# A change to a kernel

A Trainium2 kernel in Tile. Each change is traced through the code before it is run; then its result is given, and at the end why.

## The inputs

The reference program's inputs, by name, type and shape:

~~~text
x: float32 [3327, 256]
adj: float32 [3327, 3327]
L0_gnn_W: float32 [256, 256]
L0_gnn_b: float32 [256]
L0_ffn_Wg: float32 [8, 256]
L0_ffn_bg: float32 [8]
L0_ffn_W1: float32 [8, 1024, 256]
L0_ffn_b1: float32 [8, 1024]
L0_ffn_W2: float32 [8, 256, 1024]
L0_ffn_b2: float32 [8, 256]
L1_gnn_W_proj: float32 [256, 256]
L1_gnn_b_proj: float32 [256]
L1_gnn_W_gcn: float32 [256, 256]
L1_gnn_b_gcn: float32 [256]
L1_ffn_router_w: float32 [8, 256]
L1_ffn_w1: float32 [8, 256, 256]
L1_ffn_b1: float32 [8, 256]
L1_ffn_w2: float32 [8, 256, 256]
L1_ffn_b2: float32 [8, 256]
~~~

## The kernel

This version passes the check below. Parts that the changes do not touch are left out, as marked.

~~~python
from contextlib import ExitStack, nullcontext
from types import SimpleNamespace
import concourse.bass as bass
import concourse.tile as tile
from concourse import mybir
from concourse._compat import with_exitstack
from concourse.bass import ds, ts
from concourse.masks import make_identity
F32 = mybir.dt.float32
BF16 = mybir.dt.bfloat16
I32 = mybir.dt.int32
AF = mybir.ActivationFunctionType
ALU = mybir.AluOpType
AX = mybir.AxisListType
PSUM = bass.MemoryType.PSUM
SP = mybir.EngineType.SP
PE = mybir.EngineType.PE
DVE = mybir.EngineType.DVE
N = 3327
P = 128
NT = 26
NP = NT * P
D = 256
DC = D // P
E = 8
H = 1024
PW = 256
NPAN = NP // PW
NCHUNK = 2
CJ = NT // NCHUNK
RING = 6
PIECE = CJ * PW
TOPK = 700
GROUP = 32
TINY = 1e-30
EPS = 1e-5
K = 2
SB = 256
SG = SB // P
AWAY = 4 * SB
PAIRS_MAX = K * NP // SB
SINGLES = E
WT, ID = D, D + 1
RW = D + 2
SPARE = K * NP
EARLY_PANS = 8, 9
EARLY = 8
LATE_PAIRS = PAIRS_MAX - EARLY
LATE = LATE_PAIRS + SINGLES
YROWS = SPARE + (LATE + E) * SB
FIXED = (4, 6)
def late_order(fixed, spread):
    gap = LATE_PAIRS // fixed if spread else LATE_PAIRS + 1
    order = []
    for q in range(LATE_PAIRS):
        order.append(q)
        if (q + 1) % gap == 0 and (q + 1) // gap <= fixed:
            order.append(LATE_PAIRS + (q + 1) // gap - 1)
    return order + [q for q in range(LATE_PAIRS, LATE) if q not in order]
BEHIND = 5
BEGUN, FIRST_TILES, MORE_TILES = 12, 14, 22
WARM = 54
TIERS = 3
PLAN_ROOM = {
# ... lines 65 to 67 left out
HALF = CJ * P
PARTS = [(0, 4), (4, 3), (7, 3), (10, 3)]
SIDE = 2
UNITS = (
# ... lines 72 to 74 left out
BLK = {"wide": 2048, "xT": 512, "narrow": 512, "xT_arms": 512}
# ... lines 76 to 89 left out
def places_of(loads, ends, free):
    at = {}
    for i, q in enumerate(loads):
        at[q] = free[i] if i < RING else at[ends[i - RING]]
    return at, [at[q] for q in ends[len(loads) - RING :]]
LOADS, ENDS = zip(*(piece_orders(u, side) for u, side in zip(UNITS, (SIDE, 0))))
AT0, BLOCKS0 = places_of(LOADS[0], ENDS[0], list(range(RING)))
AT1, BLOCKS1 = places_of(LOADS[1], ENDS[1], [BLOCKS0[i] for i in (4, 5, 0, 1, 2, 3)])
FOURS = [(t, min(4, NT - t)) for t in range(0, NT, 4)]
# ... lines 99 to 123 left out
):
    nc = tc.nc
    const = ctx.enter_context(tc.tile_pool(name="const", bufs=1))
    state = ctx.enter_context(tc.tile_pool(name="state", bufs=1))
    work = ctx.enter_context(tc.tile_pool(name="work", bufs=3))
    dram = ctx.enter_context(tc.tile_pool(name="dram", bufs=1, space=bass.MemoryType.DRAM))
    psh = ctx.enter_context(tc.tile_pool(name="psh", bufs=2, space=PSUM))
    psy = ctx.enter_context(tc.tile_pool(name="psy", bufs=4, space=PSUM))
    pst = ctx.enter_context(tc.tile_pool(name="pst", bufs=2, space=PSUM))
    x = state.tile([P, NT, D], F32, name="x")
    s = state.tile([P, NT, D], F32, name="s")
    ring = [state.tile([P, PIECE], F32, name=f"ring{i}") for i in range(RING)]
    pad = state.tile([P, 4 * HALF], F32, name="pad")
    cum = state.tile([P, NT + 1, E], BF16, name="cum")
    piece_at = dict(AT0)
    def piece(pan, k):
        return ring[piece_at[pan, k]].rearrange("p (c w) -> p c w", w=PW)
# ... lines 141 to 145 left out
        at = sum(BLK[q] * (1 if q == "xT_arms" else 2) for q in blk_at)
        blk_at[name], blk_places[name] = 0, [at + i * n for i in range(1 if name == "xT_arms" else 2)]
    def blk(name, n):
        at = blk_places[name][blk_at[name] % len(blk_places[name])]
        blk_at[name] += 1
        return pad[:, at : at + n]
    proj_sb = const.tile([P, DC, D], F32, name="proj_sb")
    gates = []
    def turn_gate(w):
        g = dram.tile([E, D], F32, name=f"gate{len(gates)}")
        with nc.allow_non_contiguous_dma("a few thousand elements"):
            d = nc.sync.dma_start(out=g.rearrange("e d -> d e"), in_=w)
        gates.append(g)
        return d
    def load_tokens(t, n):
        nc.sync.dma_start(out=x[:, t : t + n, :], in_=x_in[:, t : t + n, :])
    def load_slice(pan, t, n):
        nc.sync.dma_start(out=piece(pan, 0)[:, t : t + n, :], in_=adjT[pan, 0, :, t : t + n, :])
# ... lines 164 to 172 left out
    ones_sq = const.tile([P, P], BF16, name="ones_sq")
    nc.gpsimd.memset(ones_sq, 1.0)
    warm = psy.tile([P, P], F32, name="ps_warm", tag="py")
    for _ in range(WARM):
        nc.tensor.matmul(warm, lhsT=ones_sq, rhs=ones_sq, start=True, stop=True)
    ident = const.tile([P, P], F32, name="ident")
    make_identity(nc, ident)
    ones = const.tile([P, 1], F32, name="ones")
    nc.gpsimd.memset(ones, 1.0)
    before = const.tile([P, P], BF16, name="before")
# ... lines 183 to 192 left out
    lower = const.tile([P, E, E], F32, name="lower")
    nc.gpsimd.memset(lower, 0.0)
    upto = const.tile([P, E, E], F32, name="upto")
# ... lines 196 to 200 left out
    which = const.tile([P, K, E], F32, name="which")
    for k in range(K):
        nc.gpsimd.memset(which[:, k, :], float(k))
    count_i = work.tile([P, LATE_PAIRS], I32, name="wide_i", bufs=1)
    nc.gpsimd.iota(count_i, pattern=[[1, LATE_PAIRS]], base=0, channel_multiplier=0)
    blocks = const.tile([P, LATE_PAIRS], F32, name="blocks")
    nc.gpsimd.tensor_copy(blocks, count_i)
    def counting(name, n, step):
        f = const.tile([P, n], F32, name=name)
        nc.gpsimd.tensor_scalar(f, blocks[:, 0:n], float(step), None, ALU.mult)
        return f
    starts = counting("starts", E, NP)
    slots = counting("slots", LATE_PAIRS, SB)
    slots1 = counting("slots1", SINGLES, P)
    rows = slots[:, 0 : NP // SB]
    ids_i = work.tile([P, NT, K], I32, name="wide_i", bufs=1)
    nc.gpsimd.iota(ids_i, pattern=[[K * P, NT], [1, K]], base=0, channel_multiplier=K)
    ids = const.tile([P, NT, K], F32, name="ids")
    nc.gpsimd.tensor_copy(ids, ids_i)
    spare_i = work.tile([P, LATE, SG], I32, name="wide_i", bufs=1)
    nc.gpsimd.iota(spare_i, pattern=[[SB, LATE], [P, SG]], base=SPARE, channel_multiplier=1)
    spare = const.tile([P, LATE, SG], F32, name="spare")
    nc.gpsimd.tensor_copy(spare, spare_i)
    slot_i = work.tile([P, SG], I32, name="wide_i", bufs=1)
    nc.gpsimd.iota(slot_i, pattern=[[P, SG]], base=-AWAY, channel_multiplier=1)
    slot = const.tile([P, SG], F32, name="slot")
    nc.gpsimd.tensor_copy(slot, slot_i)
    early_table = const.tile([P, 2, EARLY], I32, name="early_table")
    done = const.tile([P, E], F32, name="done")
    rows_written, early_rows, outputs, last_product, last_y = [], [], [], [], []
    after = mybir.DependencyInfo(mybir.DependencyClass.Sync, mybir.DependencyReason.DATA)
    def follow(later, earlier):
        for o in earlier:
            tc.add_manual_dep(later.ins, o.ins.name, after, reason="same rows of DRAM")
    def behind(instructions):
        if instructions and any(i is instructions[-1].ins for i in nc.cur_bb.bb.instructions):
            return tc.issue_after(instructions[-1].ins)
        return nullcontext()
    def by_feature(name, w, t=None):
        if t is None:
            t = const.tile([P, DC, w.shape[1]], F32, name=name)
        nc.gpsimd.dma_start(out=t, in_=w.rearrange("(c p) n -> p c n", p=P))
        return t
    def on_all_partitions(name, b):
        t = const.tile([P, b.shape[1]], F32, name=name)
        nc.gpsimd.dma_start(out=t, in_=b.partition_broadcast(P))
        return t
    def plain(name, a):
        t = const.tile(list(a.shape), F32, name=name)
        nc.gpsimd.dma_start(out=t, in_=a)
        return t
    gnn_b_sb = const.tile([P, D], F32, name="gnn_b_sb")
    f0_bg_sb = on_all_partitions("f0_bg_sb", f0_bg[0:1, :])
    gate = state.tile([P, E, D], F32, name="gate")
    def load_gate(g):
        nc.gpsimd.dma_start(
            out=gate.rearrange("p e d -> p (e d)"),
            in_=g.rearrange("e d -> (e d)").unsqueeze(0).partition_broadcast(P),
        )
    last_normalized = []
    def statistics(t0, n, kept=None):
        mv, guess = kept or (
            work.tile([P, n, 2], F32, name="ln_mv"), work.tile([P, n], I32, name="ln_guess")
        )
        for g in range(n):
            st = work.tile([P, 6], F32, name="ln_st")
            nc.vector.bn_stats(out=st, in_=x[:, t0 + g, :])
            nc.vector.bn_aggr(out=mv[:, g, :], in_=st)
        ve = work.tile([P, n], F32, name="ln_ve")
        nc.vector.tensor_scalar(ve, mv[:, :, 1], EPS, None, ALU.add)
        nw = work.tile([P, n], F32, name="ln_nw")
        half = nw.bitcast(I32)
        nc.vector.tensor_scalar(half, ve.bitcast(I32), 1, None, ALU.logical_shift_right)
        nc.vector.tensor_scalar(guess, half, -1.0, float(0x5F3759DF), ALU.mult, ALU.add)
        rs = guess.bitcast(F32)
        for _ in range(3):
            nc.vector.scalar_tensor_tensor(nw, rs, -0.5, rs, ALU.mult, ALU.mult)
            nc.vector.tensor_tensor(nw, nw, ve, ALU.mult)
            nc.vector.scalar_tensor_tensor(rs, nw, 1.5, rs, ALU.add, ALU.mult)
        return mv, rs
    def layernorm(t0, n, stats=None, at=0, xn=None):
        mv, rs = stats or statistics(t0, n)
        if xn is None:
            xn = work.tile([P, n, K, RW], F32, name="xn")
        for g in range(n):
            last_normalized[:] = [nc.vector.tensor_scalar(
                xn[:, g, 0, 0:D], x[:, t0 + g, :], mv[:, at + g, 0:1], rs[:, at + g : at + g + 1],
                ALU.subtract, ALU.mult,
            )]
        return xn
    def by_features(xn, n):
        return turned_tiles([xn[:, g, 0, :] for g in range(n)])
    def turned_tiles(tiles):
        n = len(tiles)
        xnT = work.tile([P, DC, n * P], F32, name="xnT", bufs=2)
        pt = pst.tile([P, DC, n * P], F32, name="pt", tag="pt")
        for g in range(n):
            for c in range(DC):
                nc.tensor.transpose(pt[:, c, ts(g, P)], tiles[g][:, ts(c, P)], ident)
        nc.scalar.copy(xnT, pt)
        return xnT
    def node_features(i, lhsT, w_sb):
        ps = psy.tile([P, D], F32, name="ps_s", tag="py")
        for c in range(DC):
            nc.tensor.matmul(
                ps, lhsT=lhsT[:, c, :], rhs=w_sb[:, c, :], start=(c == 0), stop=(c == DC - 1)
            )
        nc.scalar.copy(s[:, i, :], ps)
    def add_relu(x_tile, ps, b_sb):
        t = work.tile([P, D], F32, name="gnn_t", bufs=2)
        nc.vector.tensor_tensor(t, ps, b_sb, ALU.add)
        nc.vector.scalar_tensor_tensor(x_tile, t, 0.0, x_tile, ALU.max, ALU.add)
    def filtered(a):
        nc.vector.scalar_tensor_tensor(a, a, 0.0, a, ALU.max, ALU.mult)
        nc.scalar.activation(a, a, AF.Tanh)
    last_piece, output_loads = [], []
    waiting_pieces = []
    def expect(loads):
        waiting_pieces[:] = loads
    def load_pieces(n, prepare=None, earlier=()):
        for _ in range(min(n, len(waiting_pieces))):
            pan, k = waiting_pieces.pop(0)
            a = piece(pan, k)
            with behind(earlier):
                d = nc.sync.dma_start(out=a, in_=adjT[pan, k])
            last_piece[:] = [d]
            if prepare:
                prepare(pan, k, a)
    def aggregate(b_sb, prepare, after):
        load_pieces(RING - 2 * NCHUNK, prepare)
        for pan in range(NPAN):
            chunks = [piece(pan, k) for k in range(NCHUNK)]
            ps = [psy.tile([P, D], F32, name="ps_g", tag="py") for _ in range(PW // P)]
# ... lines 334 to 348 left out
    def half(k, h):
        return s[:, k * CJ : (k + 1) * CJ, ts(h, P)]
    def sum_features():
        b11, b12, b21, b22 = (half(k, h) for k in range(2) for h in range(2))
        t3, t2, t4, t1 = half_sums
        nc.vector.tensor_tensor(t1, b11, b12, ALU.subtract)
        nc.vector.scalar_tensor_tensor(t2, t1, -1.0, b22, ALU.mult, ALU.subtract)
        nc.vector.scalar_tensor_tensor(t4, t2, -1.0, b21, ALU.mult, ALU.subtract)
        nc.gpsimd.tensor_tensor(t3, b22, b12, ALU.subtract)
    def product(ps, b, a, first=True, hooks=()):
        hooks = dict(hooks)
        for c in range(CJ):
            nc.tensor.matmul(
                ps, lhsT=b[:, c, :], rhs=a[:, c, :], start=(first and c == 0),
                stop=(c == CJ - 1), skip_group_check=not first,
            )
            if c in hooks:
                hooks[c]()
    def add_pieces(engine, out, other):
        for lo, n in PARTS:
            part = slice(lo, lo + n)
            engine.tensor_tensor(out[:, part, :], out[:, part, :], other[:, part, :], ALU.add)
    def aggregate_first(b_sb, w, w_sb, begin, count, route, listed, freed):
        sums, waiting, copied, counts = {}, [], [], []
        units = UNITS[0]
        def start(pan):
            sums[pan] = [psy.tile([P, PW], F32, name="ps_g", tag="py") for _ in range(DC)]
        def add(pan, j):
            for c in range(DC):
                nc.tensor.matmul(
                    sums[pan][c],
                    lhsT=s[:, j, ts(c, P)],
                    rhs=piece(pan, j // CJ)[:, j % CJ, :],
                    start=(j == 0),
                    stop=(j == NT - 1),
                )
        def weigh(pan, g, it):
            ps = psh.tile([P, D], F32, name="ps_o", tag="ph")
            for c in range(DC):
                nc.tensor.matmul(
                    ps, lhsT=g[:, c, ts(it, P)], rhs=w_sb[:, c, :], start=(c == 0),
                    stop=(c == DC - 1),
                )
            add_relu(x[:, pan * (PW // P) + it, :], ps, b_sb)
        def finish():
            if not waiting:
                return
            todo = list(waiting)
            waiting.clear()
            for pan, g in todo:
                for it in range(PW // P):
                    weigh(pan, g, it)
            route([pan for pan, _ in todo])
        def finishing():
            todo = [(pan, g, it) for pan, g in waiting for it in range(PW // P)]
            pans = [pan for pan, _ in waiting]
            waiting.clear()
            hooks = {}
            for i, q in enumerate(todo):
                hooks[1 + i * 12 // len(todo)] = lambda q=q: weigh(*q)
            return hooks, pans
        def sums_of():
            return work.tile([P, DC, PW], F32, name="xnT", bufs=2)
        def copy(out, ps):
            copied.append(nc.scalar.copy(out, ps))
        def count_next():
            if counts:
                count(*counts.pop(0), copied)
        def loads(n):
            for _ in range(n):
                counts.extend(waiting_pieces[:1])
                load_pieces(1)
        def free(pan, k):
            if waiting_pieces:
                loads(1)
            else:
                freed(pan, k)
        def rest(pan, first, hooks=()):
            hooks = dict(hooks)
            for j in range(first, NT):
                add(pan, j)
                if j == first + BEHIND:
                    finish()
                if j in hooks:
                    hooks[j]()
            g = sums_of()
            for c in range(DC):
                copy(g[:, c, :], sums[pan][c])
            waiting.append((pan, g))
        def pair(p1, p2, ps_x, ps_q, ps_b, ps_z):
            a11, a12, a21, a22 = (piece(pan, k) for pan in (p1, p2) for k in range(NCHUNK))
            b11, b21, b22 = half(0, 0), half(1, 0), half(1, 1)
            t3, t2, t4, t1 = half_sums
            hooks, pans = finishing()
            product(ps_x, b11, a11, hooks=hooks)
            g1, g2 = sums_of(), sums_of()
            copy(g1[:, 0, :], ps_x)
            add_pieces(nc.vector, a11, a21)
            add_pieces(nc.gpsimd, a21, a22)
            count_next()
            route(pans)
            product(ps_q, t4, a22)
            copy(g2[:, 0, :], ps_q)
            add_pieces(nc.gpsimd, a22, a11)
            count_next()
            product(ps_b, b21, a12)
            add_pieces(nc.gpsimd, a12, a22)
            product(ps_z, t1, a21)
            copy(g2[:, 1, :], ps_z)
            free(p2, 0)
            product(ps_x, t2, a22, first=False)
            copy(g1[:, 1, :], ps_x)
            free(p2, 1)
            count_next()
            product(ps_z, b22, a12, first=False)
            free(p1, 1)
            count_next()
            product(ps_x, t3, a11, first=False, hooks={CJ - 4: listed})
            nc.vector.tensor_tensor(g1[:, 0, :], g1[:, 0, :], ps_b, ALU.add)
            nc.vector.tensor_tensor(g1[:, 1, :], g1[:, 1, :], ps_z, ALU.add)
            nc.vector.scalar_tensor_tensor(
                g2, g2, -1.0, ps_x.unsqueeze(1).to_broadcast([P, DC, PW]), ALU.mult, ALU.subtract
            )
            free(p1, 0)
            waiting.extend([(p1, g1), (p2, g2)])
        expect(LOADS[0][SIDE:])
        counts.extend(LOADS[0][:SIDE])
# ... lines 476 to 482 left out
        for pan in range(SIDE):
# ... lines 484 to 488 left out
        for _ in range(SIDE):
            count_next()
        for pan in range(SIDE):
            free(pan, 0)
        for pan in range(SIDE):
# ... lines 494 to 499 left out
        for _ in range(NCHUNK * SIDE):
            count_next()
        banks = [psy.tile([P, PW], F32, name="ps_g", tag="py") for _ in range(4)]
        for u in units[SIDE:-1]:
            begin(u[0])
            pair(*u, *banks)
            banks.append(banks.pop(0))
        sums[NPAN - 1] = banks[0:2]
        for _ in range(NCHUNK):
            count_next()
        rest(NPAN - 1, 0, {CJ: layer0.turn_first})
        return finish
    def rows_of(a, t0, n):
        return a[t0 * P : (t0 + n) * P, :].rearrange("(n p) d -> p n d", p=P)
    def scores(xns, n):
        sc = work.tile([P, n, E], F32, name="rt_sc", bufs=2)
        for g in range(n):
            xn = xns[g // 2][:, g % 2, 0, 0:D]
            for e in range(E):
                product = work.tile([P, D], F32, name="rt_product", bufs=1)
                nc.vector.scalar_tensor_tensor(
                    product, xn, 1.0, gate[:, e, :], ALU.mult, ALU.mult,
                    accum_out=sc[:, g, e : e + 1],
                )
        return sc
    def scores_by_product(xnT, n, w_sb):
        pg = pst.tile([P, n, E], F32, name="pg", tag="pt")
        for g in range(n):
            for c in range(DC):
                nc.tensor.matmul(
                    pg[:, g, :],
                    lhsT=xnT[:, c, ts(g, P)],
                    rhs=w_sb[:, c, :],
                    start=(c == 0),
                    stop=(c == DC - 1),
                )
        sc = work.tile([P, n, E], F32, name="rt_sc", bufs=2)
        nc.vector.tensor_copy(sc, pg)
        return sc
    def top_two(sc, n):
        mine = sc.unsqueeze(3).to_broadcast([P, n, E, E])
        others = sc.unsqueeze(2).to_broadcast([P, n, E, E])
        gt = work.tile([P, n, E, E], F32, name="rt_gt", bufs=1)
        eq = work.tile([P, n, E, E], F32, name="rt_eq", bufs=1)
        nc.vector.tensor_tensor(gt, others, mine, ALU.is_gt)
        nc.vector.tensor_tensor(eq, others, mine, ALU.is_equal)
        nc.vector.tensor_tensor(
            eq, eq, lower.unsqueeze(1).to_broadcast([P, n, E, E]), ALU.mult
        )
        nc.vector.tensor_tensor(gt, gt, eq, ALU.add)
        rank = work.tile([P, n, E], F32, name="rt_rank", bufs=2)
        nc.vector.tensor_reduce(rank, gt, AX.X, ALU.add)
        both = work.tile([P, n, E], BF16, name="rt_both", bufs=2)
        nc.vector.tensor_scalar(both, rank, float(K), None, ALU.is_lt)
        sel = work.tile([P, n, K, E], F32, name="rt_sel", bufs=2)
        nc.vector.tensor_tensor(
            sel,
            rank.unsqueeze(2).to_broadcast([P, n, K, E]),
            which.unsqueeze(1).to_broadcast([P, n, K, E]),
            ALU.is_equal,
        )
        return sel, chosen(sel, sc, n), both
    def chosen(sel, values, n):
        m = work.tile([P, n, K, E], F32, name="rt_m", bufs=2)
        nc.vector.tensor_tensor(
            m, sel, values.unsqueeze(2).to_broadcast([P, n, K, E]), ALU.mult
        )
        v = work.tile([P, n, K], F32, name="rt_v", bufs=2)
        nc.vector.tensor_reduce(v, m, AX.X, ALU.add)
        return v
    def weights(sc, n, bias=None):
        if bias is not None:
            nc.vector.tensor_tensor(sc, sc, bias.unsqueeze(1).to_broadcast([P, n, E]), ALU.add)
        sel, top, both = top_two(sc, n)
        d = work.tile([P, n], F32, name="rt_d", bufs=2)
        nc.vector.tensor_tensor(d, top[:, :, 1], top[:, :, 0], ALU.subtract)
        nc.scalar.activation(d, d, AF.Exp)
        w = work.tile([P, n, K], F32, name="rt_w", bufs=2)
        nc.vector.tensor_scalar(w[:, :, 0], d, 1.0, None, ALU.add)
        nc.vector.reciprocal(w[:, :, 0], w[:, :, 0])
        nc.vector.tensor_tensor(w[:, :, 1], w[:, :, 0], d, ALU.mult)
        return sel, both, w
    def normalized(t, n):
        stats = statistics(t, n)
        return [layernorm(t + at, 2, stats, at) for at in range(0, n, 2)]
    routed = []
    def list_waiting():
        while routed:
            list_tokens(*routed.pop(0))
    def list_tokens(xns, sel, both, w, t0, n, xlist, group):
        for i, xn in enumerate(xns):
            at = 2 * i
            nc.gpsimd.tensor_copy(xn[:, :, 1, 0:D], xn[:, :, 0, 0:D])
            nc.gpsimd.tensor_copy(xn[:, :, :, WT], w[:, at : at + 2, :])
            nc.gpsimd.tensor_copy(xn[:, :, :, ID], ids[:, t0 + at : t0 + at + 2, :])
        pr = pst.tile([P, n, E], F32, name="pr", tag="pt")
# ... lines 596 to 600 left out
        row = work.tile([P, n, E], F32, name="rt_row", bufs=2)
# ... lines 602 to 604 left out
        idx = work.tile([P, n * K], I32, name="rt_idx", bufs=2)
# ... lines 606 to 613 left out
    def scatter(a, index, rows_, group):
        d = nc.gpsimd.indirect_dma_start(
            out=a[:, :],
            out_offset=bass.IndirectOffsetOnAxis(ap=index, axis=0),
            in_=rows_,
            in_offset=None,
        )
        tc.declare_no_dep(d.ins, group=group, reason="all have rows of their own")
        tc.add_to_no_dep_group(group, d.ins)
        return d
    def tokens(routed, name="pl_cnt"):
        pc = pst.tile([P, E], F32, name="pc", tag="pt")
        nc.tensor.matmul(pc, lhsT=ones_sq, rhs=cum[:, routed, :], start=True, stop=True)
        cnt = work.tile([P, E], F32, name=name, bufs=1)
        nc.vector.tensor_copy(cnt, pc)
        return cnt
    room = []
    def temporary(name, *dims):
        if not room:
            t = work.tile([P, *dims], F32, name=name, bufs=1)
            return t
        free, places = room
        n = 1
        for d in dims:
            n *= d
        at = places.setdefault(name, sum(PLAN_ROOM[q] for q in places))
        assert n <= PLAN_ROOM[name]
        t = free[:, at : at + n]
        return t.rearrange("p (a b) -> p a b", b=dims[1]) if len(dims) == 2 else t
    def parts_of(cnt, less, name):
        nr = rows.shape[1]
        lim = work.tile([P, E], F32, name="pl_lim", bufs=1)
        nc.vector.tensor_scalar(lim, cnt, float(-less), None, ALU.add)
        more = work.tile([P, E, nr], F32, name="pl_more", bufs=1)
# ... lines 648 to 653 left out
        nb = work.tile([P, E], F32, name=name, bufs=1)
        nc.vector.tensor_reduce(nb, more, AX.X, ALU.add)
        return nb
    def by_tier(a):
        return a.rearrange("p (r e) -> p r e", e=E)
    def steps(nb, n):
        nv = nb.shape[1]
        tiers = nv // E
        ee = work.tile([P, tiers, E, E], F32, name="pl_ee", bufs=1)
# ... lines 663 to 669 left out
        end = work.tile([P, nv], F32, name="pl_end", bufs=1)
# ... lines 671 to 683 left out
    def in_tiers(nb, base, tiers):
        nbt = work.tile([P, tiers * E], F32, name="pl_nbt", bufs=1)
        baset = work.tile([P, tiers * E], F32, name="pl_baset", bufs=1)
        of = [slice(r * E, (r + 1) * E) for r in range(tiers)]
# ... lines 688 to 702 left out
    def ids_and_leads(v, nb, base, size):
        nv = nb.shape[1]
        nc.vector.memset(v, 1.0)
        for r in range(E, nv, E):
            nc.vector.memset(v[:, 0, r - 1 : r], float(1 - E))
        lead = v[:, 1, 0 : nv - 1]
        nc.vector.scalar_tensor_tensor(
            lead, nb[:, 0 : nv - 1], float(size), base[:, 0 : nv - 1], ALU.mult, ALU.add
        )
        nc.vector.tensor_tensor(lead, lead, base[:, 1:nv], ALU.subtract)
    def taken(out, nb, end, room):
        nc.vector.tensor_tensor(out, nb, end, ALU.subtract)
        nc.vector.tensor_scalar(out, out, float(room), 0.0, ALU.add, ALU.max)
        nc.vector.tensor_tensor(out, out, nb, ALU.min)
    def sums_before(past, v, n, m):
        nv = v.shape[2]
        sums = work.tile([P, m, n], F32, name="pl_sums", bufs=1)
        for q in range(m):
            tmp = temporary("pl_tmp", n, nv)
            nc.vector.tensor_tensor(
                tmp, past, v[:, q, :].unsqueeze(1).to_broadcast([P, n, nv]), ALU.mult
            )
            nc.vector.tensor_reduce(sums[:, q, :], tmp, AX.X, ALU.add)
        return sums
    def plan_early(pans):
# ... lines 728 to 731 left out
        v = work.tile([P, 3, 2 * E], F32, name="pl_v", bufs=1)
        ids_and_leads(v, nb2, base2, SB)
        sums = sums_before(past, v, EARLY, 2)
        row = work.tile([P, EARLY], F32, name="pl_row", bufs=1)
# ... lines 736 to 740 left out
        took2 = work.tile([P, 2 * E], F32, name="pl_took2", bufs=1)
        taken(took2, nb2, end, EARLY)
        nc.vector.tensor_tensor(done, took2[:, 0:E], took2[:, E:], ALU.add)
    def plan(place=None):
# ... lines 745 to 759 left out
        took3 = work.tile([P, TIERS * E], F32, name="pl_took3", bufs=1)
        taken(took3, nbt, end, LATE_PAIRS)
        took = work.tile([P, E], F32, name="pl_took", bufs=1)
# ... lines 763 to 765 left out
        base = work.tile([P, E], F32, name="pl_base", bufs=1)
# ... lines 767 to 771 left out
        singles_f = work.tile([P, 1], F32, name="pl_singles_f", bufs=1)
# ... lines 773 to 775 left out
    def usual(covered, small, tier=None):
        most = work.tile([P, 1], F32, name="pl_most", bufs=1)
        ok = work.tile([P, 1], F32, name="pl_ok", bufs=1)
        for i, (tiles, rows_) in enumerate(covered):
# ... lines 780 to 793 left out
        flag = work.tile([P, 1], I32, name="pl_flag", bufs=1)
        nc.vector.tensor_copy(flag, ok)
        return nc.values_load(flag[0:1, 0:1], min_val=0, max_val=1)
    def places(cnt, nb, base, size, starts_, n, at, table, own, aside):
        nv = nb.shape[1]
        end, past = steps(nb, n)
        last = work.tile([P, nv], F32, name="pl_last", bufs=1)
# ... lines 801 to 808 left out
        v = work.tile([P, 3, nv], F32, name="pl_v", bufs=1)
# ... lines 810 to 814 left out
        row = work.tile([P, n], F32, name="pl_row", bufs=1)
# ... lines 816 to 818 left out
        first = work.tile([P, n], F32, name="pl_first", bufs=1)
# ... lines 820 to 826 left out
        used = work.tile([P, n], F32, name="pl_used", bufs=1)
# ... lines 828 to 842 left out
    def experts(xlist, ys, group, fixed, n_hidden, func, w1T, b1, w2T, b2, copy, order_of_places, kept=None):
# ... lines 844 to 849 left out
        at = 0
# ... lines 851 to 860 left out
        def expert(t, late, engines):
            table, col = late[0] if t >= EARLY else early_table, col_of(t)
            if known and t >= EARLY:
                if col < known[0]:
                    return col % E
                if known[1] and engines != [SP]:
                    return known[1][col - known[0]]
            return nc.values_load(table[0:1, 0, col : col + 1], engines=engines, min_val=0, max_val=E - 1)
        def know(n):
            known[:] = [n, None]
        def know_rest(late):
            _, known[1] = nc.values_load_multi_w_load_instructions(
                late[0][0:1, 0, known[0] : LATE_PAIRS + fixed], engines=[PE, DVE], min_val=0,
                max_val=E - 1,
            )
        def col_of(t):
            return t if t < EARLY else order[t - EARLY]
        def groups_of(t):
            return SG if t < EARLY or order[t - EARLY] < LATE_PAIRS else 1
        def load(late):
            with behind([b[0] for b in loaded[-1:]]):
                load_one(late)
# ... lines 883 to 887 left out
            def view(name):
                q, at, n = where[name]
                return ring[order_of_places[(base + q) % RING]][:, at : at + n]
# ... lines 891 to 925 left out
        def turned(xb, n, place=None):
            pt = psh.tile([P, DC, n * P], F32, name="ptb", tag="ph")
            for g in range(n):
                for c in range(DC):
                    nc.tensor.transpose(pt[:, c, ts(g, P)], xb[:, g, ts(c, P)], ident)
            xT = blk("xT", DC * SB) if place is None else place
            xT = xT.rearrange("p (c b) -> p c b", c=DC)
            xT = xT[:, :, 0 : n * P]
            copy(xT, pt)
            return xT
        def first(xT, w1, bb1, n):
            hT = blk("narrow" if kept else "wide", hc_n * SB)
            hT = hT.rearrange("p (c b) -> p c b", b=SB)[:, :, 0 : n * P]
            for hc in range(hc_n):
                ps = psh.tile([P, n * P], F32, name="ps_h", tag="ph")
# ... lines 941 to 950 left out
        def second(t, late, hT):
            _, xb, _, _, w2, bb2 = loaded[t]
            col, n = col_of(t), groups_of(t)
            index = work.tile([P, SG], I32, name="index", bufs=6)[:, 0:n]
# ... lines 955 to 975 left out
            for g in range(n):
                ps = psy.tile([P, D], F32, name="ps_y", tag="py")
# ... lines 978 to 993 left out
        def turn_first():
            ready[0] = turned(loaded[0][1], groups_of(0))
# ... lines 996 to 1010 left out
        def steps_to(late, stop):
            while len(started) < stop:
                step(late, max(stop, always))
        def rest(late):
            steps_to(late, always)
            n_singles = nc.values_load(late[3][0:1, 0:1], min_val=0, max_val=SINGLES)
            with tc.If(n_singles > fixed):
                steps_to(late, total)
        def tiers_done():
            return EARLY + order.index(E - 1) + 1
        def state():
            several.clear()
            return list(started), list(loaded), dict(ready), list(outputs)
        def back_to(old):
            several.clear()
            started[:], loaded[:], outputs[:] = old[0], old[1], old[3]
            known.clear()
            ready.clear()
            ready.update(old[2])
# ... lines 1030 to 1033 left out
        )
    def load_outputs(yt, ys, t0, n, written, group=None):
        d = nc.sync.dma_start(
            out=yt,
            in_=ys[t0 * P * K : (t0 + n) * P * K, :].rearrange(
                "(n p k) d -> p n (k d)", p=P, k=K
            ),
        )
        follow(d, written)
        if group:
            tc.add_to_no_dep_group(group, d.ins)
        output_loads.append(d)
    def add_loaded(yt, t0, n):
        x_t = x[:, t0 : t0 + n, :]
        for k in range(K):
            nc.vector.tensor_tensor(x_t, x_t, yt[:, :, k * D : (k + 1) * D], ALU.add)
    def add_outputs(yt, ys, t0, n):
        load_outputs(yt, ys, t0, n, outputs)
        add_loaded(yt, t0, n)
    xlist0 = dram.tile([E * NP, RW], F32, name="xlist0")
    xlist1 = dram.tile([E * NP, RW], F32, name="xlist1")
    ys0 = dram.tile([YROWS, D], F32, name="ys0")
    ys1 = dram.tile([YROWS, D], F32, name="ys1")
    positive = const.tile([P, NPAN, PW // GROUP, NCHUNK], F32, name="positive")
    below = const.tile([P, 1], F32, name="below")
    nc.gpsimd.memset(below, -TINY)
    nc.gpsimd.memset(cum[:, 0, :], 0.0)
    def fill(*lists):
        with tc.issue_after(last_piece[0].ins):
            room_ = work.tile([P, DC, 2 * P], F32, name="h2T", bufs=2).rearrange("p c n -> p (c n)")
# ... lines 1064 to 1076 left out
            for xlist in lists:
                for e in range(E):
                    first = xlist[e * NP : e * NP + SB, :].rearrange("(g p) d -> p g d", p=P)
                    nc.sync.dma_start(out=first[:, :, 0:ID], in_=zeros)
                    with nc.allow_non_contiguous_dma("two elements of a partition"):
                        nc.sync.dma_start(
                            out=first[:, :, ID : ID + 1], in_=rows_f[:, e, :].unsqueeze(2)
                        )
    last_shift = []
    for t0, n0 in [(0, 2), (2, 2), (4, 4), (8, 4), (12, 6), (18, 8)]:
        if t0 >= 12:
            layernorm(t0, n0, xn=s[:, t0 : t0 + n0, :].unsqueeze(2))
            continue
        with behind(last_shift):
            mv, rs = statistics(t0, n0)
            shift = work.tile([P, n0], F32, name="ln_shift")
            last_shift[:] = [nc.vector.scalar_tensor_tensor(
                shift, mv[:, :, 0], -1.0, rs, ALU.mult, ALU.mult
            )]
        for g in range(n0):
            nc.scalar.activation(
                s[:, t0 + g, :], x[:, t0 + g, :], AF.Identity, bias=shift[:, g : g + 1],
                scale=rs[:, g : g + 1],
            )
    g1_wg_sb = const.tile([P, DC, D], F32, name="g1_wg_sb")
    f1_r_sb = const.tile([P, DC, E], F32, name="f1_r_sb")
    f1_b1_sb = const.tile(list(f1_b1.shape), F32, name="f1_b1_sb")
    g1_bp_sb = const.tile(list(g1_bp.shape), F32, name="g1_bp_sb")
# ... lines 1105 to 1110 left out
    ]:
        follow(nc.gpsimd.dma_start(out=t, in_=w), last_normalized)
    def count(pan, k, copied):
        for i in range(PW // GROUP):
            sign = work.tile([P, CJ, GROUP], BF16, name="sign", bufs=1)
            with behind(copied):
                nc.scalar.activation(
                    sign, piece(pan, k)[:, :, ts(i, GROUP)], AF.Sign, bias=below,
                    accum_out=positive[:, pan, i, k : k + 1],
                )
    layer0 = experts(
        xlist0, ys0, "0", FIXED[0], H, AF.Relu, f0_w1T, f0_b1, f0_w2T, f0_b2,
        nc.vector.tensor_copy, BLOCKS0,
    )
    def tiles_of(pans):
        return pans[0] * (PW // P), len(pans) * (PW // P)
    def route0(pans):
        if pans[0] == 0:
            load_gate(gates[0])
        if pans[-1] == NPAN - 1:
            list_waiting()
        t, n = tiles_of(pans)
        xns = normalized(t, n)
        routed.append((xns, *weights(scores(xns, n), n, f0_bg_sb), t, n, xlist0, "0"))
    def listed0():
        last = routed[-1][4] + routed[-1][5]
        list_waiting()
        if last == EARLY_PANS[0] * (PW // P):
            plan_early(EARLY_PANS[0])
    freed = []
    def freed0(pan, k):
        freed.append((pan, k))
        if len(freed) % NCHUNK == 0:
            layer0.load(None)
    def begin(pan):
        if pan in (1, 4):
            fill(xlist0 if pan == 1 else xlist1)
# ... lines 1148 to 1150 left out
    with tc.issue_after(last_product[0].ins):
        list_waiting()
    load_gate(gates[1])
    by_feature(None, g1_wp, proj_sb)
    nc.gpsimd.dma_start(out=gnn_b_sb, in_=g1_bg[0:1, :].partition_broadcast(P))
    ng = NPAN * PW // GROUP
    pc = pst.tile([1, ng * NCHUNK], F32, name="pcr", tag="pt")
# ... lines 1158 to 1160 left out
    sums = const.tile([1, ng], F32, name="most_sums")
    nc.vector.tensor_reduce(sums, pc.rearrange("o (n k) -> o n k", k=NCHUNK), AX.X, ALU.add)
    most_all = const.tile([1, 1], F32, name="most_all")
# ... lines 1164 to 1167 left out
    most_int = const.tile([1, 1], I32, name="most_int")
# ... lines 1169 to 1174 left out
    at = BEGUN * K * D
# ... lines 1176 to 1181 left out
    begun_stats = (
        const.tile([P, BEGUN, 2], F32, name="begun_mv"), const.tile([P, BEGUN], I32, name="begun_rs")
# ... lines 1184 to 1189 left out
    def add_begun():
        for b in begun:
            add_loaded(*b)
# ... lines 1193 to 1197 left out
        for i, (t0, n0) in enumerate(FOURS):
# ... lines 1199 to 1212 left out
    def second_features(t, xnT):
        n = 2
        h2T = work.tile([P, DC, n * P], F32, name="h2T", bufs=2)
        for oc in range(DC):
            ps = psh.tile([P, n * P], F32, name="ps_p", tag="ph")
# ... lines 1218 to 1229 left out
    def between():
        normal.clear()
        second.clear()
        waiting = []
        for pair in turned_pairs():
            waiting.append(pair)
            if len(waiting) > 1:
                second_features(*waiting.pop(0))
# ... lines 1238 to 1243 left out
        for pan in range(ahead):
            n_loads = len(begun) + (NCHUNK if pan == 0 else 0)
            load_pieces(NCHUNK, filter_behind, output_loads[0:n_loads])
    def filter_chunk(pan, k, a):
        with behind(normal if pan == ahead else ()):
            nc.vector.tensor_scalar(a, a, 0.0, None, ALU.max)
        nc.scalar.activation(a, a, AF.Square)
        nc.scalar.activation(a, a, AF.Tanh)
    def filter_behind(pan, k, a):
        first = pan == 0 and k == 0
        with tc.issue_after(normal[-2 if first else -1].ins):
            nc.vector.tensor_scalar(a, a, 0.0, None, ALU.max)
        with tc.issue_after(second[-3 if first else -2].ins):
            for q in range(4):
                part = a.rearrange("p c w -> p (c w)")[:, ts(q, PIECE // 4)]
                nc.scalar.activation(part, part, AF.Square)
                nc.scalar.activation(part, part, AF.Tanh)
    w2_all = in_s[:, 0 : E * DC * D].rearrange("p (e c d) -> p e c d", e=E, c=DC)
    def new_layer1():
        return experts(
            xlist1, ys1, "1", FIXED[1], D, AF.Gelu, f1_w1, f1_b1, f1_w2, f1_b2,
            nc.scalar.copy, BLOCKS1, kept=(EARLY // 2, w2_all, gate, f1_b1_sb),
        )
    def after1(layer1, pan):
        t, n = tiles_of([pan])
        list_waiting()
        xns = normalized(t, n)
        sc = scores(xns, n) if pan < NPAN - 1 else scores_by_product(by_features(xns[0], n), n, f1_r_sb)
# ... lines 1272 to 1276 left out
        if NPAN - 3 <= pan < NPAN - 1:
            for _ in range(NCHUNK):
                layer1.load(None)
    def panels1(layer1, turn=False):
        def after(pan):
            if pan < NPAN - 1:
                after1(layer1, pan)
                if turn and pan == NPAN - 2:
                    layer1.turn_first()
            else:
                list_waiting()
        return after
    def first_blocks(layer1):
# ... lines 1290 to 1299 left out
        with tc.issue_after(last_product[0].ins):
            list_waiting()
        return plan()
    def finish(groups):
        for i, (t, n) in enumerate(groups):
            yt = ring[i % RING][:, 0 : n * K * D].rearrange("p (n d) -> p n d", n=n)
            add_outputs(yt, ys1, t, n)
            nc.scalar.dma_start(out=rows_of(out, t, n), in_=x[:, t : t + n, :])
    with tc.If(first_usual > 0) as arms:
# ... lines 1309 to 1332 left out
        with tc.If(second_usual > 0) as inner:
            layer1.know(2 * E)
            waiting, asked, added, k = [], [], [], 0
            while len(layer1.started) < layer1.always:
# ... lines 1337 to 1343 left out
                with behind(last_y):
                    if asked and asked[0][2] + 1 < at <= layer1.always - FIXED[1]:
                        yt, tiles, _ = asked.pop(0)
                        add_loaded(yt, *tiles)
                        added.append(tiles)
                if waiting and at > waiting[0][1] + (1 if k < FIRST_TILES // 2 else 2):
                    tiles, _, written = waiting.pop(0)
                    yt = ring[k % RING][:, PIECE - 2 * K * D :].rearrange("p (n d) -> p n d", n=2)
                    load_outputs(yt, ys1, *tiles, written, "read1")
                    asked.append((yt, tiles, at))
                    k += 1
                if at in (EARLY + E, EARLY + 2 * E):
                    tiles = range(0, FIRST_TILES, 2) if at == EARLY + E else range(FIRST_TILES, MORE_TILES, 2)
                    waiting.extend(((t, 2), at, list(outputs)) for t in tiles)
            assert not (waiting or added)
            left = []
            for i, t in enumerate(range(MORE_TILES, NT)):
# ... lines 1361 to 1372 left out
    with arms.Else():
# ... lines 1374 to 1384 left out
        with tc.If(most_reg > TOPK) as many:
            with tc.tile_pool(name="topk", bufs=1) as tk:
# ... lines 1387 to 1398 left out
def topk_rows(tc, pool, places, psy, pst, adj, s, x, b_sb, ident, filtered, add_relu):
# ... lines 1400 to 1404 left out
    with tc.For_i(0, NT, 1) as i:
        nc.sync.dma_start(out=f, in_=adj[ts(i, P), :])
        filtered(f)
        thr = pool.tile([P, 1], I32, name="thr")
        nc.vector.memset(thr, 0)
        cand = pool.tile([P, 1], I32, name="cand")
        cnt = pool.tile([P, 1], F32, name="cnt_k")
        enough = pool.tile([P, 1], I32, name="enough")
# ... lines 1413 to 1422 left out
        room = pool.tile([P, 1], F32, name="room")
        nc.vector.tensor_scalar(junk, f, thr_f, None, ALU.is_gt, ALU.add, accum_out=cnt)
        nc.vector.tensor_scalar(room, cnt, -1.0, float(TOPK), ALU.mult, ALU.add)
        nc.vector.tensor_scalar(eq, f, thr_f, None, ALU.is_equal)
        lim = pool.tile([P, 1], F32, name="lim")
        nc.vector.memset(lim, 0.0)
        cand_l = pool.tile([P, 1], F32, name="cand_l")
        fits = pool.tile([P, 1], F32, name="fits")
# ... lines 1431 to 1443 left out
        for j in range(0, NT, 2):
            pt = pst.tile([P, 2, P], F32, name="ptk", tag="pt")
# ... lines 1446 to 1448 left out
        ps = psy.tile([P, D], F32, name="ps_k", tag="py")
# ... lines 1450 to 1474 left out
):
# ... lines 1476 to 1478 left out
    def columns(b, n):
        b = np.asarray(b)
        return np.moveaxis(b.reshape(*b.shape[:-1], n, P), -1, 0)
# ... lines 1482 to 1509 left out
    for name, a in arrays.items():
        a = np.ascontiguousarray(a)
        feeds[f"in_{name}"] = a
        args.append(
            nc.dram_tensor(
# ... lines 1515 to 1517 left out
    args.append(nc.dram_tensor("out_x", (NP, D), F32, kind="ExternalOutput").ap())
# ... lines 1519 to 1523 left out
~~~

## The check

Each version is built for the chip and then run in the instruction-level simulator with its race detector on. The run must end, and the outputs must be finite and agree with the reference within bounds. A version can fail by a data race, a semaphore race, a deadlock, NaN or inf, wrong values, a read of memory that it has not written, or a refusal by the build. The simulator fills memory that was never written with NaN and refuses most reads of bytes that still belong to an earlier tile. Tile gives a tile its slot at its first write; tiles of one tag take their slots in the order in which the code first writes them, while other ready work may be reordered; a deadlock over slots is found when the kernel is built.

## Change 1, to the kernel above

~~~diff
--- before.py
+++ after.py
@@ -257,7 +257,7 @@
             out=gate.rearrange("p e d -> p (e d)"),
             in_=g.rearrange("e d -> (e d)").unsqueeze(0).partition_broadcast(P),
         )
-    last_normalized = []
+    last_normalized, last_shift = [], []
     def statistics(t0, n, kept=None):
         mv, guess = kept or (
             work.tile([P, n, 2], F32, name="ln_mv"), work.tile([P, n], I32, name="ln_guess")
@@ -278,6 +278,16 @@
             nc.vector.tensor_tensor(nw, nw, ve, ALU.mult)
             nc.vector.scalar_tensor_tensor(rs, nw, 1.5, rs, ALU.add, ALU.mult)
         return mv, rs
+    def shifted(mv, rs, n):
+        shift = work.tile([P, n], F32, name="ln_shift")
+        last_shift[:] = [nc.vector.scalar_tensor_tensor(
+            shift, mv[:, :, 0], -1.0, rs, ALU.mult, ALU.mult
+        )]
+        return shift
+    def scaled(out, t, g, rs, shift):
+        nc.scalar.activation(
+            out, x[:, t, :], AF.Identity, bias=shift[:, g : g + 1], scale=rs[:, g : g + 1]
+        )
     def layernorm(t0, n, stats=None, at=0, xn=None):
         mv, rs = stats or statistics(t0, n)
         if xn is None:
@@ -288,11 +298,11 @@
                 ALU.subtract, ALU.mult,
             )]
         return xn
-    def by_features(xn, n):
-        return turned_tiles([xn[:, g, 0, :] for g in range(n)])
-    def turned_tiles(tiles):
+    def by_features(xn, n, name="xnT"):
+        return turned_tiles([xn[:, g, 0, :] for g in range(n)], name)
+    def turned_tiles(tiles, name):
         n = len(tiles)
-        xnT = work.tile([P, DC, n * P], F32, name="xnT", bufs=2)
+        xnT = work.tile([P, DC, n * P], F32, name=name, bufs=2)
         pt = pst.tile([P, DC, n * P], F32, name="pt", tag="pt")
         for g in range(n):
             for c in range(DC):
@@ -354,7 +364,7 @@
         nc.vector.tensor_tensor(t1, b11, b12, ALU.subtract)
         nc.vector.scalar_tensor_tensor(t2, t1, -1.0, b22, ALU.mult, ALU.subtract)
         nc.vector.scalar_tensor_tensor(t4, t2, -1.0, b21, ALU.mult, ALU.subtract)
-        nc.gpsimd.tensor_tensor(t3, b22, b12, ALU.subtract)
+        nc.vector.tensor_tensor(t3, b22, b12, ALU.subtract)
     def product(ps, b, a, first=True, hooks=()):
         hooks = dict(hooks)
         for c in range(CJ):
@@ -364,10 +374,10 @@
             )
             if c in hooks:
                 hooks[c]()
-    def add_pieces(engine, out, other):
+    def add_pieces(out, other):
         for lo, n in PARTS:
             part = slice(lo, lo + n)
-            engine.tensor_tensor(out[:, part, :], out[:, part, :], other[:, part, :], ALU.add)
+            nc.vector.tensor_tensor(out[:, part, :], out[:, part, :], other[:, part, :], ALU.add)
     def aggregate_first(b_sb, w, w_sb, begin, count, route, listed, freed):
         sums, waiting, copied, counts = {}, [], [], []
         units = UNITS[0]
@@ -398,7 +408,8 @@
             for pan, g in todo:
                 for it in range(PW // P):
                     weigh(pan, g, it)
-            route([pan for pan, _ in todo])
+            for _ in route([pan for pan, _ in todo]):
+                pass
         def finishing():
             todo = [(pan, g, it) for pan, g in waiting for it in range(PW // P)]
             pans = [pan for pan, _ in waiting]
@@ -443,16 +454,20 @@
             product(ps_x, b11, a11, hooks=hooks)
             g1, g2 = sums_of(), sums_of()
             copy(g1[:, 0, :], ps_x)
-            add_pieces(nc.vector, a11, a21)
-            add_pieces(nc.gpsimd, a21, a22)
+            add_pieces(a11, a21)
+            add_pieces(a21, a22)
             count_next()
-            route(pans)
+            listed()
             product(ps_q, t4, a22)
             copy(g2[:, 0, :], ps_q)
-            add_pieces(nc.gpsimd, a22, a11)
+            routing = route(pans)
+            next(routing)
+            add_pieces(a22, a11)
             count_next()
             product(ps_b, b21, a12)
-            add_pieces(nc.gpsimd, a12, a22)
+            nc.vector.tensor_tensor(g1[:, 0, :], g1[:, 0, :], ps_b, ALU.add)
+            add_pieces(a12, a22)
+            next(routing)
             product(ps_z, t1, a21)
             copy(g2[:, 1, :], ps_z)
             free(p2, 0)
@@ -463,8 +478,9 @@
             product(ps_z, b22, a12, first=False)
             free(p1, 1)
             count_next()
-            product(ps_x, t3, a11, first=False, hooks={CJ - 4: listed})
-            nc.vector.tensor_tensor(g1[:, 0, :], g1[:, 0, :], ps_b, ALU.add)
+            product(ps_x, t3, a11, first=False, hooks={3: lambda: next(routing)})
+            for _ in routing:
+                pass
             nc.vector.tensor_tensor(g1[:, 1, :], g1[:, 1, :], ps_z, ALU.add)
             nc.vector.scalar_tensor_tensor(
                 g2, g2, -1.0, ps_x.unsqueeze(1).to_broadcast([P, DC, PW]), ALU.mult, ALU.subtract
@@ -511,8 +527,8 @@
         return finish
     def rows_of(a, t0, n):
         return a[t0 * P : (t0 + n) * P, :].rearrange("(n p) d -> p n d", p=P)
-    def scores(xns, n):
-        sc = work.tile([P, n, E], F32, name="rt_sc", bufs=2)
+    def scores(xns, n, all_n=None):
+        sc = work.tile([P, all_n or n, E], F32, name="rt_sc", bufs=2)
         for g in range(n):
             xn = xns[g // 2][:, g % 2, 0, 0:D]
             for e in range(E):
@@ -522,7 +538,7 @@
                     accum_out=sc[:, g, e : e + 1],
                 )
         return sc
-    def scores_by_product(xnT, n, w_sb):
+    def scores_by_product(xnT, n, w_sb, sc=None):
         pg = pst.tile([P, n, E], F32, name="pg", tag="pt")
         for g in range(n):
             for c in range(DC):
@@ -533,7 +549,8 @@
                     start=(c == 0),
                     stop=(c == DC - 1),
                 )
-        sc = work.tile([P, n, E], F32, name="rt_sc", bufs=2)
+        if sc is None:
+            sc = work.tile([P, n, E], F32, name="rt_sc", bufs=2)
         nc.vector.tensor_copy(sc, pg)
         return sc
     def top_two(sc, n):
@@ -579,9 +596,15 @@
         nc.vector.reciprocal(w[:, :, 0], w[:, :, 0])
         nc.vector.tensor_tensor(w[:, :, 1], w[:, :, 0], d, ALU.mult)
         return sel, both, w
-    def normalized(t, n):
+    def normalized(t, n, on_scalar=False):
         stats = statistics(t, n)
-        return [layernorm(t + at, 2, stats, at) for at in range(0, n, 2)]
+        if not on_scalar:
+            return [layernorm(t + at, 2, stats, at) for at in range(0, n, 2)]
+        shift = shifted(*stats, n)
+        xns = [work.tile([P, 2, K, RW], F32, name="xn") for _ in range(0, n, 2)]
+        for g in range(n):
+            scaled(xns[g // 2][:, g % 2, 0, 0:D], t + g, g, stats[1], shift)
+        return xns
     routed = []
     def list_waiting():
         while routed:
@@ -1082,25 +1105,19 @@
                         nc.sync.dma_start(
                             out=first[:, :, ID : ID + 1], in_=rows_f[:, e, :].unsqueeze(2)
                         )
-    last_shift = []
     for t0, n0 in [(0, 2), (2, 2), (4, 4), (8, 4), (12, 6), (18, 8)]:
         if t0 >= 12:
             layernorm(t0, n0, xn=s[:, t0 : t0 + n0, :].unsqueeze(2))
             continue
         with behind(last_shift):
             mv, rs = statistics(t0, n0)
-            shift = work.tile([P, n0], F32, name="ln_shift")
-            last_shift[:] = [nc.vector.scalar_tensor_tensor(
-                shift, mv[:, :, 0], -1.0, rs, ALU.mult, ALU.mult
-            )]
+            shift = shifted(mv, rs, n0)
         for g in range(n0):
-            nc.scalar.activation(
-                s[:, t0 + g, :], x[:, t0 + g, :], AF.Identity, bias=shift[:, g : g + 1],
-                scale=rs[:, g : g + 1],
-            )
+            scaled(s[:, t0 + g, :], t0 + g, g, rs, shift)
     g1_wg_sb = const.tile([P, DC, D], F32, name="g1_wg_sb")
     f1_r_sb = const.tile([P, DC, E], F32, name="f1_r_sb")
     f1_b1_sb = const.tile(list(f1_b1.shape), F32, name="f1_b1_sb")
+    f0_wg_sb = const.tile([P, DC, E], F32, name="f0_wg_sb")
     g1_bp_sb = const.tile(list(g1_bp.shape), F32, name="g1_bp_sb")
     for t, w in [
         (gnn_b_sb, g0_b[0:1, :].partition_broadcast(P)),
@@ -1108,6 +1125,7 @@
         (f1_r_sb, f1_rT.rearrange("(c p) n -> p c n", p=P)),
         (f1_b1_sb, f1_b1),
         (g1_bp_sb, g1_bp),
+        (f0_wg_sb, f0_wgT.rearrange("(c p) n -> p c n", p=P)),
     ]:
         follow(nc.gpsimd.dma_start(out=t, in_=w), last_normalized)
     def count(pan, k, copied):
@@ -1130,9 +1148,18 @@
         if pans[-1] == NPAN - 1:
             list_waiting()
         t, n = tiles_of(pans)
-        xns = normalized(t, n)
-        routed.append((xns, *weights(scores(xns, n), n, f0_bg_sb), t, n, xlist0, "0"))
+        xns = normalized(t, n, on_scalar=True)
+        yield
+        by_product = 2 if n == 4 else 0
+        sc = scores(xns, n - by_product, n)
+        yield
+        if by_product:
+            scores_by_product(by_features(xns[1], 2, "h2T"), 2, f0_wg_sb, sc[:, 2:4, :])
+        yield
+        routed.append((xns, *weights(sc, n, f0_bg_sb), t, n, xlist0, "0"))
     def listed0():
+        if not routed:
+            return
         last = routed[-1][4] + routed[-1][5]
         list_waiting()
         if last == EARLY_PANS[0] * (PW // P):
~~~

### Trace

1. The diff in order, without judgement.
 - `last_shift` moves up beside `last_normalized`.
 - `shifted` and `scaled` are factored out: tag `ln_shift` and ScalarE Identity activations.
 - `by_features` gains `name="xnT"`; `turned_tiles` gains a required `name`.
 - `t3` and every `add_pieces` move from GpSimd to VectorE.
 - `finish` drains `route` as a generator.
 - `pair` calls `listed()` before routing and advances `routing` in parts. The `ps_b` add moves earlier.
 - `scores` gets `all_n`; `scores_by_product` gets `sc`.
 - `normalized` gets `on_scalar`, using tag `xn`.
 - The opening loop uses the helpers.
 - New const `f0_wg_sb` is [P, 2, 8] F32, 64 bytes a partition, loaded by a GpSimd DMA.
 - `route0` becomes a generator with three yields; for n = 4 it uses tags `h2T` and `pt`.
 - `listed0` returns at once when `routed` is empty.

2. `shifted` writes `ln_shift` as `mean * -1 * rs`. `scaled` computes `rs*x + shift`, equal to `(x-mean)*rs`. The columns match: `shift[:, g]`, `rs[:, g]`, tile `t + g`. In the opening loop `last_shift` is empty on the first trip, so `behind` gives `nullcontext()`, as before. The arithmetic holds.

3. `turned_tiles(tiles, name)` has no default. The printed caller passes a name. `turned_pairs` is partly left out, so whether it calls `turned_tiles` directly is not visible and is not held against the version.

4. `t3` and the piece sums on VectorE are float32 SBUF operands with the same values. The chain `a11+=a21`, `a21+=a22`, `a22+=a11`, `a12+=a22` keeps its code order. Product `t4 * a22` is traced before `a22` is altered, and Tile tracks that write after read. No operand becomes illegal.

5. Does the moved `ps_b` add read a finished bank? `product(ps_b, b21, a12)` is a complete group with `stop` at c = 12, and nothing later in this pair accumulates into `ps_b`. `g1[:, 0, :]` was written by `copy(g1[:, 0, :], ps_x)`. The VectorE add has one PSUM input and an SBUF output, which is legal. This closes.

6. Generator accounting: `next` runs after `copy(g2[:, 0, :], ps_q)`, again after the a12 sum, and again in the hook at c = 3. `for _ in routing` then runs the tail that appends to `routed`. There are three yields and three `next` calls, so no StopIteration arises. In `finish` the loop drains everything.

7. Scores for n = 4: `scores(xns, 2, 4)` creates sc [P, 4, 8] and writes columns 0 and 1 from `xns[0]`. `scores_by_product(by_features(xns[1], 2, "h2T"), 2, f0_wg_sb, sc[:, 2:4, :])` writes 2 and 3. For n = 2 all columns come from `scores`. The `h2T` shape [P, 2, 256] matches the other users; `pt` is 2*256*4 = 2048 bytes, one bank. Transposes read `xn[:, g, 0, ts(c, P)]`, columns 0 to 255, written by `scaled`. Every byte has a writer.

8. Does `plan_early` still precede the first early load? NPAN = 13 and SIDE = 2, so the pairs are (2,3), (4,5), (6,7), (8,9), (10,11), with pan 12 last (the `UNITS` lines are left out, but `begin` tests pan 4 and the tail uses `NPAN - 1`). Pair (8,9) routes pans 6 and 7: t = 12, n = 4, last = 16 = 8*2. Its listing now occurs in pair (10,11) after the first product, and `plan_early` follows there. Of 26 pieces, 6 fit the ring, so 20 frees feed loads: 4 from the sides and 16 from four pairs. The first `freed` is therefore in pair (10,11), at `free(p2, 0)`, after `listed()`. The order holds.

9. How many `xn` tiles are live? The tag comes from `work`, bufs=3, with no override. Middle trip, pair (6,7): `listed()` is traced first and lists the pans routed by pair (4,5), whose two tiles end there; then `route` makes two more. Each new pair of tiles is first written after the older listing in code order. Three slots suffice.

10. Last trip. Pair (10,11) lists pans 6 and 7, then routes pans 8 and 9 into tiles A and B; `routed` holds one entry when the pair ends. Previously the hook `{CJ - 4: listed}` emptied it inside the same pair. Next comes `rest(NPAN - 1, 0, ...)`. At j = 5, `finish()` finds (10, g1) and (11, g2) and calls `route([10, 11])`. Inside `route0`, `pans[-1] == NPAN - 1` is 11 == 12, false, so `list_waiting()` is skipped. `normalized` makes tiles C and D. C takes the third slot; D needs the slot of A or B.

11. Can A or B be released by reordering? Their remaining accessors are in `list_tokens` for pans 8 and 9: the GpSimd copies, the WT and ID fills, and the row scatter. That call is traced only at a later `list_waiting()`, the route of pan 12 being the next printed one. Some body lines are left out, but the printed `pr = pst.tile([P, n, E], ..., tag="pt")`, `row` and `idx` ahead of `scatter(a, index, rows_, group)` show that the scatter needs places derived from `pr`.

12. Could the scheduler run that later listing first? Tag `pt` has an order of its own. Route (10,11) has n = 4, so `by_features(xns[1], ...)` creates a `pt` tile whose first write is a transpose of D. It precedes `pr` of the pans 8 and 9 listing. First writes within a tag follow code order, so `pr` cannot be written before that `pt`. The cycle is: D's first write waits for A's or B's release; their scatters wait for `idx`, from `pr`; `pr` waits behind `pt`; `pt` needs D. Two `pt` slots do not help, because the order itself blocks.

13. Is there a `listed` call or an earlier listing in between? After the pair loop the code has `sums[NPAN - 1] = banks[0:2]`, two `count_next()` calls and `rest`. `count` writes only `sign` and `positive`. The hook at j = 13 is `turn_first`, past j = 5, and it only turns a loaded block. Nothing lists pans 8 and 9 before D.

14. Remaining places: `rt_sel`, `rt_both` and `rt_w` have two slots and two outstanding routes, which fits alone. `f0_wg_sb` is loaded behind `last_normalized` and tracked by Tile before its matmul read. The provenance of `f0_wgT` is in the left-out signature.

15. Forecast: the arithmetic and the generator hold, but delaying the listing by a pair leaves A and B unlisted when C and D are requested from three `xn` slots, and the `pt` order closes a cycle on every schedule. The build should report a slot deadlock. The left-out caller of `turned_tiles` is the only visible rival, and it is unproven.

Verdict before the run: it deadlocks (chance of passing: 7 in 100).

### Result

The version deadlocked.

~~~text
DeadlockException: Deadlock detected!
Tile pl_v_3349 (needed by I-3350, InstMemset from kernel.py::728) is waiting for a slot of tag 'pl_v' (without tag= or offset=, a tile's tag is its name) of pool 'work' (bufs=1); all of that tag's slots are held by pl_v_3303.
Tile xn_2717 (needed by I-2966, InstTensorCopy from kernel.py::617) is waiting for a slot of tag 'xn' (without tag= or offset=, a tile's tag is its name) of pool 'work' (bufs=3); all of that tag's slots are held by xn_2430, xn_2431, xn_2716.
If the tiles on a line above must be live at the same time, raise bufs= for their tag or give some of them another tag.
  line 1546, in kernel: with tile.TileContext(nc) as tc:
~~~

## Trying a fix

Steps 10 to 13 found it: xn_2430 and xn_2431 are A and B, xn_2716 is C, and xn_2717 is D, short of a slot among bufs=3. A repair must list pans 8 and 9 before `finish()` routes 10 and 11. The `pl_v` wait is likely fallout.

~~~diff
--- before.py
+++ after.py
@@ -524,5 +524,5 @@
         for _ in range(NCHUNK):
             count_next()
-        rest(NPAN - 1, 0, {CJ: layer0.turn_first})
+        rest(NPAN - 1, 0, {BEHIND - 1: listed, CJ: layer0.turn_first})
         return finish
     def rows_of(a, t0, n):
~~~

The hook runs at j = 4, one step before `finish()`. It puts `pr` of pans 8 and 9 ahead of the `pt` that needs D, so A and B end before C and D need slots. `last` is 20 there, so `plan_early` is not repeated. Pan 12 lists 10 and 11 first. The risk is a fault hidden by the deadlock, in the left-out early loads, the `h2T` sharing with `fill`, or the rounding of near-tied scores. Chance of passing: 82 in 100.

The patched version passed the check.

The pass confirms that listing pans 8 and 9 before the next route removes the deadlock, and that the `pl_v` wait was fallout; the patched version was not run on a chip. The patch cures the fault for the check and keeps every part of the change. The order that it adds is that the listing of pans 8 and 9 is traced before the route of pans 10 and 11. A `listed()` after the pair loop would likely do too; no run tested it. The try's "must" is too strict: the message also offers a higher `bufs=` for the tag, and a fourth `xn` slot would let D be written while A and B are held, if SBUF has the room; no run tested that either.

## Why change 1 failed

The deciding rule is stated with the check: Tile gives a tile its slot at its first write, and tiles of one tag are first written in the order in which the code writes them. So a listing that is traced after the next route cannot free its `xn` tiles early, because its own `pt` tile must come after one that the next route has still to fill.

Before the change, the hook `{CJ - 4: listed}` listed each routed group within the same pair. The last pair therefore left nothing unlisted for `finish()`.

On a chip. The build stops while the instructions are being ordered, so no program exists and nothing reaches a chip.

The trace in hindsight. The forecast of a deadlock was right. Steps 10 to 12 decided it. The message shows the slot count, two older tiles and one new one held, but not the `pt` link or the pan numbers; the passing run of the patched version bears out the missing listing. One detail of step 1 is false: not every `add_pieces` moved from GpSimd, since the sum into `a11` was already `add_pieces(nc.vector, a11, a21)`. Nothing in the forecast rests on it.

Step 8 rested on left-out `UNITS` lines, step 11 on partly left-out `list_tokens`. The exception came on leaving `tile.TileContext(nc)`, after tracing, so the doubts about the required `name` in step 3, StopIteration in step 6 and the name `f0_wgT` in step 14 were already settled by the first run.

To carry over. When a change delays the call that consumes a routed group past the next group's creation, count the tag's live tiles at the loop's exit too, where a different caller such as `finish` takes over. Then check whether another tag's first-write order stops the delayed consumer from running early.
